# A change to a kernel

A Trainium2 kernel in raw Bass. Each change is traced through the code before it is run; then its result is given, and at the end why.

## The inputs

From the reference program:

~~~python
kernel_name = 'mk_xattn_ffn_d1_seqx_r4_d0751e'
_drawn_inputs = setup_inputs
def setup_inputs(seed: int=0):
    np.random.seed(seed)
    _w = jnp.asarray
    def _rec_inputs():
        import jax
        import jax.numpy as jnp
        _rk = jax.random.key(seed)
        x = -0.000125 + 0.9999 * jax.random.normal(jax.random.fold_in(_rk, 1), (16, 256, 256), jnp.float32)
        _lenS = 256 - jax.random.randint(jax.random.fold_in(_rk, 7), (16,), 0, max(1, 256 // 4) + 1, jnp.int32)
        _lenS2 = 256 - jax.random.randint(jax.random.fold_in(_rk, 8), (16,), 0, max(1, 256 // 4) + 1, jnp.int32)
        _ctx_1024P = jax.random.normal(jax.random.fold_in(_rk, 11), (16, 16, 256), jnp.float32)
        _ctx_1024c = jax.random.dirichlet(jax.random.fold_in(_rk, 511), 0.3 * jnp.ones((16,), jnp.float32), (16, 256))
        _ctx_1024t = jnp.einsum('bsk,bkd->bsd', _ctx_1024c, _ctx_1024P)
        _ctx_1024t = _ctx_1024t * jax.lax.rsqrt(jnp.mean(jnp.square(_ctx_1024t)) + 1e-12) * 0.953939
        ctx_1024 = -1.52775e-05 + 0.999936 * (_ctx_1024t + 0.3 * jax.random.normal(jax.random.fold_in(_rk, 611), (16, 256, 256), jnp.float32))
        return (x, ctx_1024)
    x, ctx_1024 = _rec_inputs()
    def _L0_xattn_setup():
        import jax, jax.numpy as jnp
        import numpy as np
        import math
        NHEADS = 16
        CAUSAL = True
        NEG_INF = -1e+18
        key = jax.random.key(seed)
        kq, kk, kv = jax.random.split(key, 3)
        B, S, D = (4, 2048, 256)
        q = jax.random.normal(kq, (B, S, D), dtype=jnp.float32)
        k = jax.random.normal(kk, (B, S, D), dtype=jnp.float32)
        v = jax.random.normal(kv, (B, S, D), dtype=jnp.float32)
        return {'q': q, 'k': k, 'v': v}
    _L0_xattn_all = _L0_xattn_setup()
    _L0_xattn_in = {k: v for k, v in _L0_xattn_all.items() if k in ()}
    del _L0_xattn_all
    def _L0_ffn_setup():
        import jax, jax.numpy as jnp
        import numpy as np
        B, S, D, H, E = (4, 512, 256, 1024, 8)
        key = jax.random.key(seed)
        ks = jax.random.split(key, 8)
        s_d = 1.0 / np.sqrt(D)
        s_h = 1.0 / np.sqrt(H)
        return {'x': jax.random.normal(ks[0], (B, S, D), dtype=jnp.float32), 'gate_w': jax.random.uniform(ks[1], (E, D), jnp.float32, -s_d, s_d), 'gate_b': jax.random.uniform(ks[2], (E,), jnp.float32, -s_d, s_d), 'w1': jax.random.uniform(ks[3], (E, H, D), jnp.float32, -s_d, s_d), 'b1': jax.random.uniform(ks[4], (E, H), jnp.float32, -s_d, s_d), 'w2': jax.random.uniform(ks[5], (E, D, H), jnp.float32, -s_h, s_h), 'b2': jax.random.uniform(ks[6], (E, D), jnp.float32, -s_h, s_h)}
    _L0_ffn_all = _L0_ffn_setup()
    _L0_ffn_in = {k: v for k, v in _L0_ffn_all.items() if k in ('gate_w', 'gate_b', 'w1', 'b1', 'w2', 'b2')}
    del _L0_ffn_all
    return {'x': x, 'ctx_1024': ctx_1024, 'L0_ffn_gate_w': _L0_ffn_in['gate_w'], 'L0_ffn_gate_b': _L0_ffn_in['gate_b'], 'L0_ffn_w1': _L0_ffn_in['w1'], 'L0_ffn_b1': _L0_ffn_in['b1'], 'L0_ffn_w2': _L0_ffn_in['w2'], 'L0_ffn_b2': _L0_ffn_in['b2']}
def setup_inputs(seed=0):
    import zlib
    import numpy as np
    out = dict(_drawn_inputs(seed))
    spreads = {}
    factors = {'L0_ffn_b1': 5.159, 'L0_ffn_b2': 4.053}
    for name, (base, spread) in spreads.items():
        noise = np.random.default_rng([zlib.crc32(name.encode()), seed]).standard_normal(out[name].shape)
        drawn = base * np.exp(spread * noise) if base else spread * noise
        out[name] = jnp.asarray(drawn.astype(out[name].dtype))
    for name, factor in factors.items():
        out[name] = (out[name] * factor).astype(out[name].dtype)
    return out
~~~

## The kernel

This version passes the check below.

~~~python
from contextlib import ExitStack
import numpy as np
import concourse.bass as bass
from concourse import mybir
F32 = mybir.dt.float32
F16 = mybir.dt.float16
BF16 = mybir.dt.bfloat16
I32 = mybir.dt.int32
ALU = mybir.AluOpType
ACT = mybir.ActivationFunctionType
AX_X = mybir.AxisListType.X
P = 128
HEADS = 16
EPS = 1e-5
MASKED = -4e18
W_SCALE = 64.0
G = 2
SKIPPED_ROW = 1 << 20
class Mark:
    def __init__(self, sem, value, at):
        self.sem, self.value, self.at = sem, value, at
class Queue:
    def __init__(self, sem):
        self.sem, self.steps, self.count, self.free = sem, [], 0, 0.0
    def run(self, engine):
        waited = {}
        for marks, issue, sem, inc in self.steps:
            for m in marks:
                if waited.get(m.sem, 0) < m.value:
                    engine.wait_ge(m.sem, m.value)
                    waited[m.sem] = m.value
            issue(engine).then_inc(sem, inc)
class Op:
    def __init__(self, queue, waits, issue, us, name=None, dma=None, kbytes=0):
        self.queue, self.waits, self.issue, self.us, self.name = queue, waits, issue, us, name
        self.dma, self.kbytes = dma, kbytes
class Order:
    WAKE = 0.13
    def __init__(self):
        self.marks, self.dma_free = {}, 0.0
    def start(self, op):
        at = op.queue.free
        for w in op.waits:
            if w is None:
                continue
            if not isinstance(w, Mark):
                if w[1] < 0:
                    continue
                if w not in self.marks:
                    return None
                w = self.marks[w]
            at = max(at, w.at + self.WAKE)
        return at
    def commit(self, op, at):
        marks = [w if isinstance(w, Mark) else self.marks[w] for w in op.waits
                 if w is not None and (isinstance(w, Mark) or w[1] >= 0)]
        q = op.queue
        q.free = at + op.us
        if op.dma:
            sem, value = op.dma
            q.steps.append((marks, op.issue, sem, 16))
            self.dma_free = max(self.dma_free, q.free + 0.8) + op.kbytes / 350.0
            m = Mark(sem, value, self.dma_free + 1.7)
        else:
            q.count += 1
            q.steps.append((marks, op.issue, q.sem, 1))
            m = Mark(q.sem, q.count, q.free)
        if op.name:
            self.marks[op.name] = m
        return m
    def merge(self, lanes):
        backs, lanes = zip(*lanes)
        wanted = [next(lane, None) for lane in lanes]
        while any(wanted):
            ready = [(self.start(op), n) for n, op in enumerate(wanted) if op is not None]
            ready = [(at + backs[n], n, at) for at, n in ready if at is not None]
            if not ready:
                raise RuntimeError(f"every lane waits: {[(n, o.name, o.waits) for n, o in enumerate(wanted) if o]}")
            _, n, at = min(ready)
            m = self.commit(wanted[n], at)
            try:
                wanted[n] = lanes[n].send(m)
            except StopIteration:
                wanted[n] = None
def xattn_moe_kernel(nc, x, ctx_in, gate_w, gate_b, w1, b1, w2, b2, out):
    T, D = x.shape
    E = gate_b.shape[1]
    H = w1.shape[2] * P // D
    HD = D // HEADS
    KD, KH = D // P, H // P
    NT = T // P
    NG = NT // G
    BANDS = HEADS // 2
    NTILES = NT + E - 1
    STRIDE = T + 2 * P
    ROW = D + 4
    HALF = 512
    SCALE = 1.0 / float(np.sqrt(HD))
    WC = H
    CHUNKS = 2 * E * KD * H // WC
    assert KD * H == KH * D
    dve_us = lambda n: 0.065 + n / 960
    act_us = lambda n: 0.21 + n / 1200
    pool_us = lambda n: 0.1 + n * 0.0021
    pe_us = lambda n: max(n, 64) / 2400 + 0.003
    pe32_us = lambda n: max(0.213, 4 * n / 2400)
    def band_size(b):
        return 2 * G * (2 * b + 2) * HD
    sorted_rows = nc.dram_tensor("sorted_rows", [E * STRIDE, ROW], F32).ap()
    BLOCKS = H // HALF + 1
    bias_rows = nc.dram_tensor("bias_rows", [E, BLOCKS * 3, HALF], BF16).ap()
    stack = ExitStack()
    with stack:
        def sb(name, shape, dt=F32):
            return stack.enter_context(nc.sbuf_tensor(name, shape, dt))
        def ps(name):
            return stack.enter_context(nc.psum_tensor(name, [P, HALF], F32))
        def sem(name):
            return stack.enter_context(nc.semaphore(name))
        ident = sb("ident", [P, P])
        minus_ident = sb("minus_ident", [P, P], F16)
        before = sb("before", [P, P], BF16)
        ones_bf = sb("ones_bf", [P, P], BF16)
        ones_row = sb("ones_row", [1, P])
        minus_half = sb("minus_half", [P, G])
        first_wins = sb("first_wins", [P, G, E])
        region = sb("region", [P, G, E])
        gate_sb = sb("gate_sb", [P, KD, E])
        gate_b_sb = sb("gate_b_sb", [1, E])
        w1_hi, w1_lo, w2_hi, w2_lo = [sb(n, [P, E * KD * H], F16) for n in ("w1_hi", "w1_lo", "w2_hi", "w2_lo")]
        XR = 4
        x_sb = sb("x_sb", [P, XR, G * D])
        c_sb = sb("c_sb", [P, 2, G * D])
        vt_sb = sb("vt_sb", [P, 2, G * D])
        q_sb = sb("q_sb", [P, G * D])
        a_sb = sb("a_sb", [P, 2, G * D])
        s_sb = sb("s_sb", [P, G * D])
        d_sb = sb("d_sb", [P, G * D])
        o_sb = sb("o_sb", [P, G * D])
        DVE_BANDS = tuple(reversed(range(BANDS - 2)))
        TOP = 4
        TQ = HEADS - TOP
        TC = TOP * G * HEADS
        PR = 2
        prod = sb("prod", [P, PR, band_size(DVE_BANDS[0])])
        pprod = sb("pprod", [P, 2, TC * HD])
        passed = sb("passed", [P, G, D], BF16)
        xstat = sb("xstat", [P, 2, 4, G])
        rowmax = sb("rowmax", [P, 2, HEADS * G])
        rowsum = sb("rowsum", [P, 2, HEADS * G])
        pay = sb("pay", [P, 2, G, ROW])
        stat1 = sb("stat1", [P, 2, 4, G])
        xn1 = sb("xn1", [P, G * D])
        route = sb("route", [P, 6, G * E])
        top = sb("top", [P, 2, G])
        onehot = sb("onehot", [P, NT, E], BF16)
        seen = sb("seen", [P, NT + 1, E], BF16)
        slot_f = sb("slot_f", [P, G])
        slot_i = sb("slot_i", [P, 2, G], I32)
        used = sb("used", [1, E])
        left = sb("left", [1, E])
        pick_hot = sb("pick_hot", [1, E])
        pick_v = sb("pick_v", [1, 4])
        plan = sb("plan", [1, NTILES], I32)
        count_i = sb("count_i", [1, E], I32)
        FR = 4
        rows = sb("rows", [P, FR, ROW])
        brow = sb("brow", [BLOCKS * 3, 2, HALF], BF16)
        block_sum = sb("block_sum", [BLOCKS * 3, BLOCKS, P], BF16)
        xn2 = sb("xn2", [P, D])
        xt_hi = sb("xt_hi", [P, D], F16)
        xt_lo = sb("xt_lo", [P, D], F16)
        h_parts = sb("h_parts", [P, 2 * 2 * H], F16)
        h_hi = [h_parts[:, n * 2 * H:n * 2 * H + H] for n in range(2)]
        h_lo = [h_parts[:, n * 2 * H + H:(n + 1) * 2 * H] for n in range(2)]
        w_in = [h_parts[:, n * 2 * WC:(n + 1) * 2 * WC].bitcast(F32) for n in range(2)]
        q_ps, a_ps, r_ps, m_ps, h0_ps, h1_ps, y_bank, top_ps = [ps(n) for n in
            ("q_ps", "a_ps", "r_ps", "m_ps", "h0_ps", "h1_ps", "y_ps", "top_ps")]
        h_ps = (h0_ps, h1_ps)
        xt2_ps, y_ps = m_ps[:, 0:D], y_bank[:, 0:D]
        LG = r_ps[:, 0:G * E]
        RK = r_ps[:, G * E:2 * G * E]
        CN = r_ps[:, 2 * G * E:2 * G * E + E]
        pe, act, dve, pool, sp = [Queue(sem(n)) for n in ("s_pe", "s_act", "s_dve", "s_pool", "s_sp")]
        s_x = [sem(f"s_x{n}") for n in range(XR)]
        s_c = [sem(f"s_c{n}") for n in range(2)]
        s_w = [sem(f"s_w{n}") for n in range(2)]
        s_gate, s_bias_in, s_bias_out, s_fill = [sem(n) for n in ("s_gate", "s_bias_in", "s_bias_out", "s_fill")]
        s_scatter = [sem(f"s_scatter{n}") for n in range(2)]
        s_rows = [sem(f"s_rows{n}") for n in range(FR)]
        s_brow = [sem(f"s_brow{n}") for n in range(2)]
        s_out = [sem(f"s_out{n}") for n in range(FR)]
        x_v = x.rearrange("(i p g) d -> i p (g d)", p=P, g=G)
        c_v = ctx_in.rearrange("(i p g) d -> i p (g d)", p=P, g=G)
        KB_GROUP = P * G * D * 4 / 1024
        def load_x():
            for i in range(NG):
                r = i % XR
                yield Op(sp, [("x1", i - XR)], lambda e, i=i, r=r: e.dma_start(x_sb[:, r, :], x_v[i]),
                         0.5, ("x", i), (s_x[r], 16 * (i // XR + 1)), KB_GROUP)
        def load_context():
            for i in range(NG):
                c = i % 2
                yield Op(sp, [("qk", i - 2), ("qk_pool", i - 2), ("vt", i - 2)],
                         lambda e, i=i, c=c: e.dma_start(c_sb[:, c, :], c_v[i]),
                         0.5, ("c", i), (s_c[c], 16 * (i // 2 + 1)), KB_GROUP)
        def weights():
            def load(n):
                src = (w1, w2)[n % 2].rearrange("p e w -> p (e w)")[:, n // 2 * WC:(n // 2 + 1) * WC]
                return Op(sp, [("weight_lo", n - 2, WC // HALF - 1)], lambda e: e.dma_start(w_in[n % 2], src),
                          0.5, ("weight_in", n), (s_w[n % 2], 16 * (n // 2 + 1)), P * WC * 4 / 1024)
            yield load(0)
            yield load(1)
            for n in range(CHUNKS):
                at = n // 2 * WC
                hi, lo = ((w1_hi, w1_lo), (w2_hi, w2_lo))[n % 2]
                high = yield Op(act, [("weight_in", n)], lambda e, n=n, hi=hi, at=at: e.activation(
                    hi[:, at:at + WC], w_in[n % 2], ACT.Copy, scale=W_SCALE), act_us(WC))
                if n % 2:
                    yield Op(dve, [high], lambda e, n=n, hi=hi, lo=lo, at=at: e.scalar_tensor_tensor(
                        out=lo[:, at:at + WC], in0=w_in[n % 2], scalar=W_SCALE, in1=hi[:, at:at + WC],
                        op0=ALU.mult, op1=ALU.subtract), dve_us(WC), ("weight_lo", n, WC // HALF - 1))
                    if n + 2 < CHUNKS:
                        yield load(n + 2)
                    continue
                for c in range(WC // HALF):
                    cols = slice(at + c * HALF, at + (c + 1) * HALF)
                    yield Op(pe, [("weight_in", n), ("weight_lo", n - 2, c), ("ident", 0)],
                             lambda e, n=n, c=c: e.matmul(
                                 h_ps[c][:], ident[:], w_in[n % 2][:, c * HALF:(c + 1) * HALF],
                                 start=True, stop=False), pe32_us(HALF))
                    k = yield Op(pe, [high, ("minus_ident", 0)], lambda e, c=c, hi=hi, cols=cols: e.matmul(
                        h_ps[c][:], minus_ident[:], hi[:, cols], start=False, stop=True), pe_us(HALF))
                    yield Op(act, [k], lambda e, c=c, lo=lo, cols=cols: e.activation(
                        lo[:, cols], h_ps[c][:], ACT.Copy, scale=W_SCALE),
                             act_us(HALF), ("weight_lo", n, c))
                if n + 2 < CHUNKS:
                    yield load(n + 2)
            M["weights", 0] = M["weight_lo", CHUNKS - 1, WC // HALF - 1]
            M["weights", 1] = M["weight_lo", CHUNKS - 2, WC // HALF - 1]
        def small_constants():
            k = yield Op(pool, [], lambda e: e.memset(ident[:], 1.0), 0.2)
            yield Op(pool, [k], lambda e: e.affine_select(
                out=ident[:], in_=ident[:], compare_op=ALU.is_equal, fill=0.0, base=0,
                pattern=[[-1, P]], channel_multiplier=1), 0.25, ("ident", 0))
            yield Op(pool, [("ident", 0)], lambda e: e.tensor_scalar(
                minus_ident[:], ident[:], -1.0 / W_SCALE, 0.0, ALU.mult, ALU.add), 0.25, ("minus_ident", 0))
            k = yield Op(pool, [], lambda e: e.memset(ones_bf[:], 1.0), 0.2)
            yield Op(pool, [k], lambda e: e.affine_select(
                out=before[:], in_=ones_bf[:], compare_op=ALU.is_gt, fill=0.0, base=0,
                pattern=[[1, P]], channel_multiplier=-1), 0.25, ("before", 0))
            yield Op(pool, [], lambda e: e.memset(minus_half[:], -0.5), 0.1, ("minus_half", 0))
            k = yield Op(pool, [], lambda e: e.memset(block_sum[:], 1.0), 0.3)
            k = yield Op(pool, [k], lambda e: e.affine_select(
                out=block_sum[:], in_=block_sum[:], compare_op=ALU.is_ge, fill=0.0, base=0,
                pattern=[[-3, BLOCKS], [0, P]], channel_multiplier=1), 0.5)
            yield Op(pool, [k], lambda e: e.affine_select(
                out=block_sum[:], in_=block_sum[:], compare_op=ALU.is_ge, fill=0.0, base=2,
                pattern=[[3, BLOCKS], [0, P]], channel_multiplier=-1), 0.5, ("block_sum", 0))
            yield Op(dve, [], lambda e: e.memset(s_sb[:], MASKED), 0.6, ("masked", 0))
            yield Op(dve, [], lambda e: e.memset(seen[:, 0, :], 0.0), 0.1)
            yield Op(dve, [], lambda e: e.memset(ones_row[:], 1.0), 0.1)
            for n in range(E):
                yield Op(dve, [], lambda e, n=n: e.memset(first_wins[:, :, n], float(E - n)), 0.1)
                yield Op(dve, [], lambda e, n=n: e.memset(region[:, :, n], float(n * STRIDE)), 0.1)
                yield Op(dve, [], lambda e, n=n: e.memset(used[:, n:n + 1], float(E - 1 - n) / E), 0.1,
                         ("tables", 0) if n == E - 1 else None)
        BW = BLOCKS * HALF
        setup = pprod[0:E].rearrange("p a b -> p (a b)")
        bias_wide = setup[:, 0:BW]
        bias_parts = setup[:, BW:BW + 3 * BW // 2].bitcast(BF16).rearrange("p (n w) -> p n w", n=3)
        def small_inputs():
            z = yield Op(dve, [], lambda e: e.memset(bias_wide[:, H + D:], 0.0), 0.1)
            yield Op(sp, [], lambda e: e.dma_start(bias_wide[:, 0:H], b1), 0.5, None, (s_bias_in, 32), 32)
            k = yield Op(sp, [], lambda e: e.dma_start(bias_wide[:, H:H + D], b2), 0.5, None, (s_bias_in, 32), 8)
            yield Op(sp, [], lambda e: e.dma_start(gate_sb[:], gate_w), 0.5, None, (s_gate, 32), 8)
            yield Op(sp, [], lambda e: e.dma_start(gate_b_sb[:], gate_b), 0.5, ("gate", 0), (s_gate, 32), 1)
            us = dve_us(BW)
            k = yield Op(dve, [k], lambda e: e.tensor_scalar(
                bias_wide[:, 0:H], bias_wide[:, 0:H], W_SCALE, None, ALU.mult), us)
            k = yield Op(dve, [k], lambda e: e.tensor_scalar(
                bias_wide[:, H:H + D], bias_wide[:, H:H + D], W_SCALE * W_SCALE, None, ALU.mult), us)
            for n in range(3):
                k = yield Op(dve, [k], lambda e, n=n: e.tensor_copy(bias_parts[:, n, :], bias_wide), us)
                if n < 2:
                    k = yield Op(dve, [k], lambda e, n=n: e.tensor_tensor(
                        bias_wide, bias_wide, bias_parts[:, n, :], ALU.subtract), us)
            for n in range(3):
                yield Op(sp, [k], lambda e, n=n: e.dma_start(
                    bias_rows.rearrange("e (c n) w -> e c n w", n=3)[:, :, n, :],
                    bias_parts[:, n, :].rearrange("e (c w) -> e c w", c=BLOCKS)),
                         0.5, ("bias_rows", 0), (s_bias_out, 48), 8)
        def ln_stats(src, st, passed, waits):
            for g in range(G):
                k = yield Op(act, waits, lambda e, g=g: e.activation(
                    passed(g), src(g), ACT.Identity, accum_out=st[:, 0, g:g + 1]), act_us(D) + 0.09)
            k = yield Op(pool, [k], lambda e: e.tensor_scalar(
                st[:, 0, :], st[:, 0, :], -1.0 / D, 0.0, ALU.mult, ALU.add), 0.16)
            for g in range(G):
                k2 = yield Op(act, [k], lambda e, g=g: e.activation(
                    passed(g), src(g), ACT.Square, bias=st[:, 0, g:g + 1], accum_out=st[:, 1, g:g + 1]),
                    act_us(D) + 0.09)
            k = yield Op(pool, [k2], lambda e: e.tensor_scalar(
                st[:, 1, :], st[:, 1, :], 1.0 / D, EPS, ALU.mult, ALU.add), 0.16)
            return k
        def x_stats():
            for i in range(NG):
                st = xstat[:, i % 2]
                x_g = lambda g, i=i: x_sb[:, i % XR, g * D:(g + 1) * D]
                k = yield from ln_stats(x_g, st, lambda g: passed[:, g],
                                        [("x", i), ("q_psum", i - 2), ("q", i - 2), ("q_shift", i - 1)])
                k = yield Op(pool, [k, ("minus_half", 0)], lambda e, st=st: e.tensor_tensor(
                    st[:, 2, :], st[:, 1, :], minus_half[:], ALU.pow), 0.63)
                yield Op(pool, [k], lambda e, st=st: e.tensor_tensor(
                    st[:, 3, :], st[:, 0, :], st[:, 2, :], ALU.mult), 0.15, ("q_shift", i))
        def queries(dst, name, frees):
            for i in range(NG):
                st = xstat[:, i % 2]
                for g in range(G):
                    o = dst.rearrange("p (h g d) -> p g h d", h=HEADS, g=G)[:, g]
                    s = x_sb[:, i % XR, g * D:(g + 1) * D].rearrange("p (h d) -> p h d", h=HEADS)
                    yield Op(act, [("q_shift", i)] + frees(i), lambda e, g=g, o=o, s=s, st=st: e.activation(
                        o, s, ACT.Identity, scale=st[:, 2, g:g + 1], bias=st[:, 3, g:g + 1]),
                        act_us(D) + 0.1, (name, i) if g == G - 1 else None)
        def turned_values():
            for i in range(NG):
                v = c_sb[:, i % 2, :].rearrange("p (g k d) -> p g d k", g=G, k=HEADS)
                o = vt_sb[:, i % 2, :].rearrange("p (g d k) -> p g d k", g=G, k=HEADS)
                for g in range(G):
                    yield Op(act, [("c", i), ("pv", i - 2), ("pv_pool", i - 2)],
                             lambda e, g=g, o=o, v=v: e.copy(o[:, g], v[:, g]), act_us(D),
                             ("vt", i) if g == G - 1 else None)
        def qk_operands(b, q, c):
            K = 2 * b + 2
            q_ = q[:, 2 * b * G * HD:(2 * b + 2) * G * HD].rearrange("p (qg d) -> p qg d", d=HD)
            c_ = c.rearrange("p (g k d) -> p g (k d)", g=G, k=HEADS)[:, :, 0:K * HD]
            return (q_.unsqueeze(2).to_broadcast([P, 2 * G, K, HD]),
                    c_.unsqueeze(1).to_broadcast([P, 2, G, K * HD]))
        def pv_operands(b, a, v):
            K = 2 * b + 2
            a_ = a[:, 2 * b * G * HEADS:(2 * b + 2) * G * HEADS].rearrange("p (qg k) -> p qg k", k=HEADS)[:, :, 0:K]
            v_ = v.rearrange("p (gd k) -> p gd k", k=HEADS)[:, :, 0:K]
            return (a_.unsqueeze(2).to_broadcast([P, 2 * G, HD, K]),
                    v_.unsqueeze(1).to_broadcast([P, 2, G * HD, K]))
        def product(kind, i, b, dst, waits, name):
            n, K = band_size(b), 2 * b + 2
            if kind == "qk":
                in0, in1 = qk_operands(b, q_ps[:], c_sb[:, i % 2, :])
                o = dst[:, 0:n].rearrange("p (qg k d) -> p qg k d", qg=2 * G, k=K)
            else:
                in0, in1 = pv_operands(b, a_ps[:], vt_sb[:, i % 2, :])
                o = dst[:, 0:n].rearrange("p (qg d k) -> p qg d k", qg=2 * G, k=K)
            return Op(dve, waits, lambda e: e.tensor_tensor(o, in0, in1, ALU.mult), dve_us(n), name)
        def band_sum(kind, i, b, src, waits, name):
            n, K = band_size(b), 2 * b + 2
            if kind == "qk":
                o = s_sb[:, 2 * b * G * HEADS:(2 * b + 2) * G * HEADS] \
                    .rearrange("p (qg k) -> p qg k", k=HEADS)[:, :, 0:K]
                v = src[:, 0:n].rearrange("p (qg k d) -> p qg k d", k=K, d=HD)
            else:
                o = o_sb[:, 2 * b * G * HD:(2 * b + 2) * G * HD]
                v = src[:, 0:n].rearrange("p (qgd k) -> p qgd k", k=K)
            return Op(dve, waits, lambda e: e.tensor_reduce(o, v, AX_X, ALU.add), dve_us(n), name)
        def top_products():
            def one(kind, i):
                if kind == "qk":
                    ready, dst = [("q", i), ("c", i), ("bias_rows", 0)], pprod[:, 0, :]
                    fixed = q_sb[:, TQ * G * HD:].rearrange("p (q g d) -> p q g d", q=TOP, g=G)
                    moving = c_sb[:, i % 2, :].rearrange("p (g kd) -> p g kd", g=G)
                else:
                    ready, dst = [("a", i), ("vt", i), ("bias_rows", 0)], pprod[:, 1, :]
                    fixed = a_sb[:, i % 2, TQ * G * HEADS:].rearrange("p (q g k) -> p q g k", q=TOP, g=G)
                    moving = vt_sb[:, i % 2, :].rearrange("p (g dk) -> p g dk", g=G)
                o = dst.rearrange("p (qg m n) -> p qg m n", qg=TOP * G, m=HEADS)
                fixed = fixed.rearrange("p q g n -> p (q g) n").unsqueeze(2).to_broadcast([P, TOP * G, HEADS, HD])
                moving = moving.unsqueeze(1).to_broadcast([P, TOP, G, HEADS * HD])
                return Op(pool, ready + [(kind + "_top_added", i - 1)],
                          lambda e: e.tensor_tensor(o, fixed, moving, ALU.mult), pool_us(TC * HD), (kind + "_pool", i))
            yield one("qk", 0)
            for i in range(NG):
                if i + 1 < NG:
                    yield one("qk", i + 1)
                yield one("pv", i)
        def top_sums():
            def one(kind, i, bank_read):
                src = pprod[:, ("qk", "pv").index(kind), :].rearrange("p (c n) -> p c n", n=HD)
                acc = top_ps[:, ("qk", "pv").index(kind) * TC:][:, 0:TC]
                for n in range(HD):
                    yield Op(pe, [(kind + "_pool", i), bank_read, ("ident", 0)],
                             lambda e, n=n: e.matmul(acc, ident[:], src[:, :, n], start=n == 0, stop=n == HD - 1),
                             pe32_us(TC), (kind + "_top_added", i) if n == HD - 1 else None)
                free, dst = [(("minus_max", i - 1), s_sb), (("attended", i - 1), o_sb)][kind == "pv"]
                return (yield Op(act, [(kind + "_top_added", i), free, ("masked", 0)],
                                 lambda e: e.copy(dst[:, TQ * G * HEADS:], acc), act_us(TC), (kind + "_top", i)))
            k = yield from one("qk", 0, None)
            for i in range(NG):
                if i + 1 < NG:
                    k = yield from one("qk", i + 1, k)
                k = yield from one("pv", i, k)
        prod_free = [None] * PR
        prod_next = [0]
        def vector_bands(kind, i):
            if kind == "qk":
                ready, free = [("q_psum", i), ("c", i)], [("minus_max", i - 1), ("masked", 0)]
            else:
                ready, free = [("a_psum", i), ("vt", i)], [("attended", i - 1)]
            behind = None
            for b in DVE_BANDS + (None,):
                if b is not None:
                    r = prod_next[0] % PR
                    prod_next[0] += 1
                    k = yield product(kind, i, b, prod[:, r, :], ready + [prod_free[r]],
                                      (kind, i) if b == DVE_BANDS[-1] else None)
                if behind:
                    pb, pr, pk = behind
                    prod_free[pr] = yield band_sum(kind, i, pb, prod[:, pr, :], [pk] + free, (kind + "_sum", i, pb))
                behind = (b, r, k)
        def attention():
            for i in range(NG + 1):
                if i < NG:
                    yield from vector_bands("qk", i)
                    sums = [("qk_sum", i, b) for b in DVE_BANDS] + [("qk_top", i)]
                    s = s_sb[:]
                    corner = bass.AP(tensor=s.tensor, offset=s.offset + 1, ap=[
                        list(s.ap[0]), [2 * G * HEADS + 2, BANDS], [HEADS, G]])
                    k = yield Op(dve, sums, lambda e, corner=corner: e.memset(corner, MASKED), 0.08)
                    for q in range(TQ, HEADS - 2, 2):
                        late = s[:, q * G * HEADS:(q + 2) * G * HEADS] \
                            .rearrange("p (qg k) -> p qg k", k=HEADS)[:, :, q + 2:]
                        k = yield Op(dve, [("qk_top", i)], lambda e, late=late: e.memset(late, MASKED), 0.08)
                    yield Op(dve, [k, ("minus_max", i - 2)], lambda e, i=i: e.tensor_reduce(
                        rowmax[:, i % 2, :], s_sb[:].rearrange("p (qg k) -> p qg k", k=HEADS), AX_X, ALU.max),
                        dve_us(G * D), ("max", i))
                if i > 0:
                    j = i - 1
                    yield Op(dve, [("a", j), ("attended", j - 2)], lambda e, j=j: e.tensor_reduce(
                        rowsum[:, j % 2, :], a_sb[:, j % 2, :].rearrange("p (qg k) -> p qg k", k=HEADS),
                        AX_X, ALU.add), dve_us(G * D), ("sum", j))
                    yield from vector_bands("pv", j)
                    yield Op(dve, [("sum", j)], lambda e, j=j: e.reciprocal(
                        rowsum[:, j % 2, :], rowsum[:, j % 2, :]), 0.27, ("inverse", j))
        def softmax():
            for i in range(NG):
                st = s_sb[:].rearrange("p (qg k) -> p qg k", k=HEADS)
                mx = rowmax[:, i % 2, :].unsqueeze(2).to_broadcast([P, HEADS * G, HEADS])
                dt = d_sb[:].rearrange("p (qg k) -> p qg k", k=HEADS)
                yield Op(pool, [("max", i), ("a", i - 1), ("a_psum", i - 1)],
                         lambda e, st=st, mx=mx, dt=dt: e.tensor_tensor(dt, st, mx, ALU.subtract),
                         pool_us(G * D), ("minus_max", i))
                yield Op(act, [("minus_max", i), ("pv_pool", i - 2), ("sum", i - 2)],
                         lambda e, i=i: e.activation(a_sb[:, i % 2, :], d_sb[:], ACT.Exp, scale=SCALE),
                         act_us(G * D), ("a", i))
                yield Op(act, [("minus_max", i), ("pv", i - 1)],
                         lambda e: e.activation(a_ps[:], d_sb[:], ACT.Exp, scale=SCALE),
                         act_us(G * D), ("a_psum", i))
        def residual(i):
            r = i % 2
            o = o_sb[:].rearrange("p (qg d) -> p qg d", d=HD)
            inv = rowsum[:, r, :].unsqueeze(2).to_broadcast([P, HEADS * G, HD])
            k = yield Op(pool, [("inverse", i), ("pv_top", i)] + [("pv_sum", i, b) for b in DVE_BANDS],
                         lambda e: e.tensor_tensor(o, o, inv, ALU.mult), pool_us(G * D))
            for g in range(G):
                xo = x_sb[:, i % XR, g * D:(g + 1) * D].rearrange("p (q d) -> p q d", q=HEADS)
                oo = o_sb[:].rearrange("p (q g d) -> p g q d", q=HEADS, g=G)[:, g]
                po = pay[:, r, g, 0:D].rearrange("p (q d) -> p q d", q=HEADS)
                yield Op(pool, [k, ("scatter", i - 2), ("q", i), ("q_psum", i)],
                         lambda e, xo=xo, oo=oo, po=po: e.tensor_tensor(po, xo, oo, ALU.add),
                         pool_us(D), ("x1", i) if g == G - 1 else None)
            M["attended", i] = M["x1", i]
        def row_tails(i):
            r = i % 2
            yield Op(pool, [("scatter", i - 2)], lambda e: e.iota(
                pay[:, r, :, :].bitcast(I32)[:, :, D + 2], pattern=[[1, G]], base=i * P * G, channel_multiplier=G),
                0.08, ("ids", i))
            yield Op(pool, [("scatter", i - 2)], lambda e: e.memset(pay[:, r, :, D + 3], 0.0), 0.04, ("pad", i))
        def gate(i):
            r = i % 2
            st = stat1[:, r]
            k = yield from ln_stats(lambda g: pay[:, r, g, 0:D], st, lambda g: xn1[:, g * D:(g + 1) * D],
                                    [("x1", i), ("logits", i - 1)])
            k = yield Op(pool, [k, ("minus_half", 0)], lambda e: e.tensor_tensor(
                pay[:, r, :, D + 1], st[:, 1, :], minus_half[:], ALU.pow), 0.63)
            shift = yield Op(pool, [k], lambda e: e.tensor_tensor(
                pay[:, r, :, D], st[:, 0, :], pay[:, r, :, D + 1], ALU.mult), 0.15, ("ln1_shift", i))
            for g in range(G):
                k = yield Op(act, [shift, ("logits", i - 1)], lambda e, g=g: e.activation(
                    xn1[:, g * D:(g + 1) * D], pay[:, r, g, 0:D], ACT.Identity,
                    scale=pay[:, r, g, D + 1:D + 2], bias=pay[:, r, g, D:D + 1]), act_us(D) + 0.1, ("xn1", i))
            for n in range(G * KD):
                k2 = yield Op(pe, [k, ("ident", 0), ("slots", i - 1),
                                     ("pick", picks_after(i - 1) - 1)], lambda e, n=n: e.transpose(
                    r_ps[:, n * P:(n + 1) * P], xn1[:, n * P:(n + 1) * P], ident[:]), 0.21)
            k = yield Op(act, [k2], lambda e: e.copy(xn1[:], r_ps[:]), act_us(G * D))
            for g in range(G):
                o = LG[:, g * E:(g + 1) * E]
                for k_ in range(KD):
                    n = g * KD + k_
                    yield Op(pe, [k, ("gate", 0)], lambda e, n=n, k_=k_, o=o: e.matmul(
                        o, xn1[:, n * P:(n + 1) * P], gate_sb[:, k_, :], start=(k_ == 0), stop=False), 0.43)
                yield Op(pe, [("tables", 0)], lambda e, o=o: e.matmul(
                    o, ones_row[:], gate_b_sb[:], start=False, stop=True), 0.43, ("logits", i) if g == G - 1 else None)
        def choose(i):
            v = [route[:, n, :].rearrange("p (g e) -> p g e", g=G) for n in range(6)]
            lg = LG.rearrange("p (g e) -> p g e", g=G)
            bc = lambda n: top[:, n, :].unsqueeze(2).to_broadcast([P, G, E])
            oh = onehot[:, i * G:(i + 1) * G, :]
            k = yield Op(dve, [("logits", i)], lambda e: e.tensor_reduce(top[:, 0, :], lg, AX_X, ALU.max), 0.08)
            k = yield Op(dve, [k], lambda e: e.tensor_tensor(v[0], lg, bc(0), ALU.is_ge), 0.08)
            k = yield Op(dve, [k, ("tables", 0)], lambda e: e.tensor_tensor(v[1], v[0], first_wins[:], ALU.mult), 0.08)
            k = yield Op(dve, [k], lambda e: e.tensor_reduce(top[:, 1, :], v[1], AX_X, ALU.max), 0.08)
            k = yield Op(dve, [k], lambda e: e.tensor_tensor(oh, v[1], bc(1), ALU.is_equal), 0.08, ("hot", i))
            for n in range(i * G, (i + 1) * G):
                k = yield Op(dve, [k], lambda e, n=n: e.tensor_tensor(
                    seen[:, n + 1, :], seen[:, n, :], onehot[:, n, :], ALU.add), 0.08,
                    ("seen", i) if n == (i + 1) * G - 1 else None)
        def rank(i):
            for g in range(G):
                n = i * G + g
                o = RK[:, g * E:(g + 1) * E]
                yield Op(pe, [("hot", i), ("before", 0)], lambda e, n=n, o=o: e.matmul(
                    o, before[:], onehot[:, n, :], start=True, stop=False), 0.06)
                yield Op(pe, [("seen", i)], lambda e, n=n, o=o: e.matmul(
                    o, ones_bf[:], seen[:, n, :], start=False, stop=True), 0.06)
            yield Op(pe, [], lambda e: e.matmul(CN, ones_bf[:], seen[:, (i + 1) * G, :], start=True, stop=True),
                     0.06, ("ranked", i))
        def scatter(i):
            r = i % 2
            v = [route[:, n, :].rearrange("p (g e) -> p g e", g=G) for n in range(6)]
            rk = RK.rearrange("p (g e) -> p g e", g=G)
            k = yield Op(dve, [("ranked", i)], lambda e: e.tensor_tensor(v[2], rk, region[:], ALU.add), 0.08)
            k = yield Op(dve, [k], lambda e: e.tensor_tensor(
                v[3], v[2], onehot[:, i * G:(i + 1) * G, :], ALU.mult), 0.08)
            k = yield Op(dve, [k], lambda e: e.tensor_reduce(slot_f[:], v[3], AX_X, ALU.add), 0.08)
            k = yield Op(dve, [k, ("scatter", i - 2)], lambda e: e.tensor_copy(slot_i[:, r, :], slot_f[:]),
                         0.08, ("slots", i))
            for g in range(G):
                yield Op(pool, [k, ("ids", i), ("pad", i), ("ln1_shift", i), ("x1", i)],
                         lambda e, g=g: e.indirect_dma_start(
                             out=sorted_rows, out_offset=bass.IndirectOffsetOnAxis(ap=slot_i[:, r, g:g + 1], axis=0),
                             in_=pay[:, r, g, :], in_offset=None, bounds_check=E * STRIDE - 1, oob_is_err=False),
                         1.04, ("scatter", i) if g == G - 1 else None, (s_scatter[r], 16 * G * (i // 2 + 1)), 130)
        def picks_after(i):
            n = (i + 1) * G * P - E * (P - 1)
            return NTILES if i == NG - 1 else max(0, (n - 1) // P + 1)
        group_of = {}
        for i in range(NG):
            for j in range(picks_after(i - 1), picks_after(i)):
                group_of[j] = i
        def pick(j, i):
            k = yield Op(dve, [("ranked", i), ("tables", 0), ("pick", j - 1), ("plan", j - 1)],
                         lambda e: e.tensor_tensor_reduce(
                             left[:], CN[0:1, :], used[:], 1.0, -1e9, ALU.add, ALU.max, pick_v[:, 0:1]), 0.09)
            k = yield Op(dve, [k], lambda e: e.tensor_scalar(
                pick_hot[:], left[:], pick_v[:, 0:1], None, ALU.is_equal), 0.13)
            k = yield Op(dve, [k], lambda e: e.tensor_tensor_reduce(
                left[:], pick_hot[:], used[:], 1.0, 0.0, ALU.mult, ALU.add, pick_v[:, 1:2]), 0.09)
            yield Op(dve, [k], lambda e: e.tensor_scalar(
                plan[:, j:j + 1], pick_v[:, 1:2], -float(E), float(E - 1), ALU.mult, ALU.add), 0.07, ("plan", j))
            yield Op(dve, [k], lambda e: e.scalar_tensor_tensor(
                out=used[:], in0=pick_hot[:], scalar=-float(P), in1=used[:], op0=ALU.mult, op1=ALU.add),
                0.08, ("pick", j))
        def fill():
            filler = prod[:, 0, 0:2 * ROW].rearrange("p (r c) -> p r c", r=2)
            k = yield Op(dve, [("ranked", NG - 1)], lambda e: e.tensor_copy(count_i[:], CN[0:1, :]), 0.08)
            k2 = yield Op(pool, [("pv_sum", NG - 1, b) for b in DVE_BANDS],
                          lambda e: e.memset(filler, 0.0), 0.6)
            k2 = yield Op(pool, [k2], lambda e: e.memset(filler.bitcast(I32)[:, :, D + 2], SKIPPED_ROW), 0.1)
            for n in range(E):
                def issue(eng, n=n):
                    count = eng.value_load(count_i[0:1, n:n + 1], min_val=0, max_val=T)
                    row = nc.snap(count + n * STRIDE, min_val=0, max_val=E * STRIDE - 2 * P)
                    return eng.dma_start(
                        sorted_rows[bass.ds(row, 2 * P), :].rearrange("(p r) c -> p r c", r=2), filler)
                yield Op(sp, [k, k2], issue, 0.6, ("filled", 0), (s_fill, 16 * E), 260)
        def residuals():
            for i in range(NG):
                yield from residual(i)
                yield from row_tails(i)
        def gates():
            for i in range(NG):
                yield from gate(i)
        def routing():
            for i in range(NG):
                yield from choose(i)
                yield from rank(i)
                yield from scatter(i)
        def picks():
            for i in range(NG):
                for j in range(picks_after(i - 1), picks_after(i)):
                    yield from pick(j, i)
        def fetch():
            for j in range(NTILES):
                r, i = j % FR, group_of[j]
                waits = [("plan", j), ("scatter", i), ("scatter", i - 1), ("stored", j - FR)]
                if i == NG - 1:
                    waits.append(("filled", 0))
                def issue_rows(eng, j=j, r=r):
                    u = eng.value_load(plan[0:1, j:j + 1], min_val=0, max_val=E * (T + P))
                    row = nc.snap((u & (E - 1)) * STRIDE + (u >> (E.bit_length() - 1)),
                                  min_val=0, max_val=E * STRIDE - P)
                    return eng.dma_start(rows[:, r, :], sorted_rows[bass.ds(row, P), :])
                def issue_bias(eng, j=j, r=r):
                    u = eng.value_load(plan[0:1, j:j + 1], min_val=0, max_val=E * (T + P))
                    e_ = nc.snap(u & (E - 1), min_val=0, max_val=E - 1)
                    return eng.dma_start(brow[:, j % 2, :].unsqueeze(1), bias_rows[bass.ds(e_, 1), :, :]
                                         .rearrange("e r w -> r e w"))
                yield Op(sp, waits, issue_rows, 0.7, ("rows", j), (s_rows[r], 16 * (j // FR + 1)), 130)
                yield Op(sp, [("plan", j), ("bias_rows", 0), ("down_bias", j - 2)], issue_bias, 0.6,
                         ("brow", j), (s_brow[j % 2], 16 * (j // 2 + 1)), 8)
        def expert_inputs():
            for j in range(NTILES):
                r = j % FR
                k = yield Op(act, [("rows", j), ("expert_t", j - 1)], lambda e, r=r: e.activation(
                    xn2[:], rows[:, r, 0:D], ACT.Identity, scale=rows[:, r, D + 1:D + 2], bias=rows[:, r, D:D + 1]),
                    act_us(D) + 0.1)
                for k_ in range(KD):
                    k2 = yield Op(pe, [k, ("xt_lo", j - 1), ("ident", 0)], lambda e, k_=k_: e.transpose(
                        xt2_ps[:, k_ * P:(k_ + 1) * P], xn2[:, k_ * P:(k_ + 1) * P], ident[:]),
                        0.21, ("expert_t", j) if k_ == KD - 1 else None)
                k = yield Op(act, [k2, ("up", j - 1)], lambda e: e.copy(xt_hi[:], xt2_ps), act_us(D), ("xt_hi", j))
                yield Op(dve, [k, ("up", j - 1)], lambda e: e.tensor_tensor(
                    xt_lo[:], xt2_ps, xt_hi[:], ALU.subtract), dve_us(D), ("xt_lo", j))
        weights_at = {}
        def up(j):
            def first(eng):
                u = eng.value_load(plan[0:1, j:j + 1], min_val=0, max_val=E * (T + P))
                weights_at[j] = nc.snap((u & (E - 1)) * (KD * H), min_val=0, max_val=(E - 1) * KD * H)
                return eng.matmul(h_ps[0][:, 0:P], brow[:, j % 2, 0:P], block_sum[:, 0, :], start=True, stop=False)
            for n in range(KH):
                c, at = n * P // HALF, n * P % HALF
                o = h_ps[c][:, at:at + P]
                if n == 0:
                    yield Op(pe, [("xt_lo", j), ("xt_hi", j), ("brow", j), ("weights", 0), ("weights", 1), ("plan", j), ("block_sum", 0),
                                  ("h_lo", j - 1, 0)], first, 0.3)
                else:
                    yield Op(pe, [("h_lo", j - 1, c)], lambda e, o=o, c=c, at=at: e.matmul(
                        o, brow[:, j % 2, at:at + P], block_sum[:, c, :], start=True, stop=False), pe_us(P))
                for k_ in range(KD):
                    for w, xt in ((w1_hi, xt_hi), (w1_hi, xt_lo), (w1_lo, xt_hi)):
                        last = k_ == KD - 1 and w is w1_lo
                        name = ("up_part", j, c) if last and (n + 1) * P % HALF == 0 else None
                        k = yield Op(pe, [], lambda e, o=o, n=n, k_=k_, w=w, xt=xt, last=last: e.matmul(
                            o, w[:, bass.ds(weights_at[j] + (k_ * H + n * P), P)],
                            xt[:, k_ * P:(k_ + 1) * P], start=False, stop=last), pe_us(P), name)
            M["up", j] = k
        def down(j):
            yield Op(pe, [("y", j - 1), ("h_lo", j, 0)], lambda e: e.matmul(
                y_ps, block_sum[:, BLOCKS - 1, :], brow[:, j % 2, 0:D], start=True, stop=False), pe_us(D), ("down_bias", j))
            for n in range(KH):
                for h, w in ((h_hi, w2_hi), (h_hi, w2_lo), (h_lo, w2_hi)):
                    last = n == KH - 1 and h is h_lo
                    yield Op(pe, [("h_lo", j, n * P // HALF)], lambda e, n=n, h=h, w=w, last=last: e.matmul(
                        y_ps, h[j % 2][:, n * P:(n + 1) * P], w[:, bass.ds(weights_at[j] + n * D, D)],
                        start=False, stop=last), pe_us(D), ("down", j) if last else None)
        def ups():
            for j in range(NTILES):
                yield from up(j)
        def downs():
            for j in range(NTILES):
                yield from down(j)
        def relus():
            for j in range(NTILES):
                for c in range(H // HALF):
                    cols = slice(c * HALF, (c + 1) * HALF)
                    k = yield Op(act, [("up_part", j, c), ("down", j - 2), ("weights", 0), ("weights", 1)],
                                 lambda e, j=j, c=c, cols=cols: e.activation(h_hi[j % 2][:, cols], h_ps[c][:], ACT.Relu),
                                 act_us(HALF))
                    yield Op(dve, [k, ("down", j - 2)], lambda e, j=j, c=c, cols=cols: e.scalar_tensor_tensor(
                        out=h_lo[j % 2][:, cols], in0=h_ps[c][:], scalar=0.0, in1=h_hi[j % 2][:, cols],
                        op0=ALU.max, op1=ALU.subtract), dve_us(HALF), ("h_lo", j, c))
        def results():
            for j in range(NTILES):
                r = j % FR
                k = yield Op(dve, [("down", j)], lambda e, r=r: e.scalar_tensor_tensor(
                    out=rows[:, r, 0:D], in0=y_ps, scalar=1.0 / (W_SCALE * W_SCALE), in1=rows[:, r, 0:D],
                    op0=ALU.mult, op1=ALU.add), dve_us(D), ("y", j))
                yield Op(pool, [k], lambda e, r=r: e.indirect_dma_start(
                    out=out, out_offset=bass.IndirectOffsetOnAxis(
                        ap=rows[:, r, :].bitcast(I32)[:, D + 2:D + 3], axis=0),
                    in_=rows[:, r, 0:D], in_offset=None, bounds_check=T - 1, oob_is_err=False),
                    1.04, ("stored", j), (s_out[r], 16 * (j // FR + 1)), 128)
        order = Order()
        M = order.marks
        order.merge([
            (0.0, load_x()), (0.0, load_context()), (0.0, small_constants()), (0.0, small_inputs()),
            (0.0, fill()), (0.0, residuals()), (0.0, gates()), (0.0, routing()), (0.0, picks()), (0.0, fetch()), (0.0, results()), (0.0, expert_inputs()), (0.0, relus()),
            (0.0, downs()), (0.0, ups()), (0.0, softmax()), (0.0, x_stats()),
            (0.0, queries(q_ps[:], "q_psum", lambda i: [("qk", i - 1)])),
            (0.0, queries(q_sb[:], "q", lambda i: [("qk_pool", i - 1)])),
            (0.0, turned_values()), (0.0, top_products()), (0.0, top_sums()), (0.0, attention()), (-2.0, weights()),
        ])
        block = stack.enter_context(nc.Block())
        @block.sync
        def _(eng):
            sp.run(eng)
            for r in range(FR):
                eng.wait_ge(s_out[r], 16 * ((NTILES - r + FR - 1) // FR))
        @block.scalar
        def _(eng):
            act.run(eng)
        @block.vector
        def _(eng):
            dve.run(eng)
        @block.gpsimd
        def _(eng):
            pool.run(eng)
        @block.tensor
        def _(eng):
            pe.run(eng)
def kernel(x, ctx_1024, L0_ffn_gate_w, L0_ffn_gate_b, L0_ffn_w1, L0_ffn_b1, L0_ffn_w2, L0_ffn_b2):
    import concourse.bacc as bacc
    from concourse.bass_utils import run_bass_kernel_spmd
    B, S, D = x.shape
    E, H, _ = L0_ffn_w1.shape
    lay = np.ascontiguousarray
    arrays = {
        "x": lay(x).reshape(B * S, D),
        "ctx": lay(ctx_1024).reshape(B * S, D),
        "gate_w": lay(np.transpose(np.reshape(L0_ffn_gate_w, (E, D // P, P)), (2, 1, 0))),
        "gate_b": lay(np.reshape(L0_ffn_gate_b, (1, E))),
        "w1": lay(np.transpose(np.reshape(L0_ffn_w1, (E, H, D // P, P)), (3, 0, 2, 1))).reshape(P, E, (D // P) * H),
        "b1": lay(L0_ffn_b1),
        "w2": lay(np.transpose(np.reshape(L0_ffn_w2, (E, D, H // P, P)), (3, 0, 2, 1))).reshape(P, E, (H // P) * D),
        "b2": lay(L0_ffn_b2),
    }
    nc = bacc.Bacc("TRN2", target_bir_lowering=False, num_devices=1)
    args = [nc.dram_tensor(n, a.shape, mybir.dt.from_np(a.dtype), kind="ExternalInput").ap() for n, a in arrays.items()]
    res = nc.dram_tensor("result", (B * S, D), F32, kind="ExternalOutput").ap()
    xattn_moe_kernel(nc, *args, res)
    got = run_bass_kernel_spmd(nc, [arrays], core_ids=[0])
    return got.results[0]["result"].reshape(B, S, D)
~~~

## The check

Each version is built for the chip and then run in the instruction-level simulator with its race detector on. The run must end, and the outputs must be finite and agree with the reference within bounds. A version can fail by a data race, a semaphore race, a deadlock, NaN or inf, wrong values, a read of memory that it has not written, or a refusal by the build. The simulator fills memory that was never written with NaN and refuses most reads of bytes that still belong to an earlier tile.

## Change 1, to the kernel above

~~~diff
--- before.py
+++ after.py
@@ -137,12 +137,12 @@
         s_sb = sb("s_sb", [P, G * D])
         d_sb = sb("d_sb", [P, G * D])
         o_sb = sb("o_sb", [P, G * D])
-        DVE_BANDS = tuple(reversed(range(BANDS - 2)))
+        DVE_BANDS = (5, 0, 4, 1, 3, 2)
+        PLACE = {5: (0, 3), 0: (768, 2), 4: (896, 2), 1: (0, 5), 3: (256, 5), 2: (768, 4)}
         TOP = 4
         TQ = HEADS - TOP
         TC = TOP * G * HEADS
-        PR = 2
-        prod = sb("prod", [P, PR, band_size(DVE_BANDS[0])])
+        prod = sb("prod", [P, max(at + band_size(b) for b, (at, _) in PLACE.items())])
         pprod = sb("pprod", [P, 2, TC * HD])
         passed = sb("passed", [P, G, D], BF16)
         xstat = sb("xstat", [P, 2, 4, G])
@@ -397,8 +397,7 @@
                 if i + 1 < NG:
                     k = yield from one("qk", i + 1, k)
                 k = yield from one("pv", i, k)
-        prod_free = [None] * PR
-        prod_next = [0]
+        summed = {}
         def vector_bands(kind, i):
             if kind == "qk":
                 ready, free = [("q_psum", i), ("c", i)], [("minus_max", i - 1), ("masked", 0)]
@@ -407,14 +406,13 @@
             behind = None
             for b in DVE_BANDS + (None,):
                 if b is not None:
-                    r = prod_next[0] % PR
-                    prod_next[0] += 1
-                    k = yield product(kind, i, b, prod[:, r, :], ready + [prod_free[r]],
+                    k = yield product(kind, i, b, prod[:, PLACE[b][0]:], ready + [summed.get(PLACE[b][1])],
                                       (kind, i) if b == DVE_BANDS[-1] else None)
                 if behind:
-                    pb, pr, pk = behind
-                    prod_free[pr] = yield band_sum(kind, i, pb, prod[:, pr, :], [pk] + free, (kind + "_sum", i, pb))
-                behind = (b, r, k)
+                    pb, pk = behind
+                    summed[pb] = yield band_sum(kind, i, pb, prod[:, PLACE[pb][0]:], [pk] + free,
+                                                (kind + "_sum", i, pb))
+                behind = (b, k)
         def attention():
             for i in range(NG + 1):
                 if i < NG:
@@ -560,7 +558,7 @@
                 out=used[:], in0=pick_hot[:], scalar=-float(P), in1=used[:], op0=ALU.mult, op1=ALU.add),
                 0.08, ("pick", j))
         def fill():
-            filler = prod[:, 0, 0:2 * ROW].rearrange("p (r c) -> p r c", r=2)
+            filler = prod[:, 0:2 * ROW].rearrange("p (r c) -> p r c", r=2)
             k = yield Op(dve, [("ranked", NG - 1)], lambda e: e.tensor_copy(count_i[:], CN[0:1, :]), 0.08)
             k2 = yield Op(pool, [("pv_sum", NG - 1, b) for b in DVE_BANDS],
                           lambda e: e.memset(filler, 0.0), 0.6)
~~~

### Trace

1. The diff, hunk by hunk.
- Hunk 1: `DVE_BANDS` goes from (5,4,3,2,1,0) to (5,0,4,1,3,2). New table `PLACE` gives each band an offset and a predecessor band. `PR` is removed, and `prod` becomes a 2-D fp32 tile.
- Hunk 2: `prod_free` and `prod_next` are replaced by the dict `summed`.
- Hunk 3: a product writes `prod[:, PLACE[b][0]:]` and waits on `summed.get(PLACE[b][1])`. A sum reads the same offset and stores its mark in `summed[pb]`. All on the vector queue, semaphore `s_dve`.
- Hunk 4: `filler` becomes `prod[:, 0:2 * ROW]`.

2. Sizes. D=256, HD=16, G=2, BANDS=8, NG=16. `band_size(b)` = 4·(2b+2)·16 = 128(b+1). The ranges in elements:
- b5: [0,768)
- b0: [768,896)
- b4: [896,1536)
- b1: [0,256)
- b3: [256,768)
- b2: [768,1152)

The maximum is 1536, equal to the old 2×768, so SBUF use is unchanged. Every `dst[:, 0:n]` lies inside the tile. The operands stay fp32 SBUF slices at element-aligned offsets, with one PSUM input per product as before.

3. How waits are emitted. `Queue.run` issues `wait_ge` only when `waited.get(m.sem, 0) < m.value`, and every vector op does `then_inc(s_dve, 1)`. The Trainium skill, "PSUM — Partial Sum Buffer", states that the VectorE queue is strict FIFO and that an increment attached to an engine instruction fires on completion. A wait for `s_dve >= n` is met once n vector ops have completed. With a FIFO queue those are the first n, so waiting on a later mark covers earlier ones. Queue order alone is not taken as protection: the Trainium skill, "VectorE: DVE Perf Modes", warns that a same-engine read-after-write without a semaphore reads stale data. Each overlap below therefore needs a wait.

4. Order within one call of `vector_bands`: P5; P0, S5; P4, S0; P1, S4; P3, S1; P2, S3; S2. In each trip the product comes first, then the sum of the band behind. `lanes[n].send(m)` returns the mark, so `summed[pb]` is set as soon as that sum is committed. Calls follow each other in the single lane `attention`: qk0, qk1, pv0, qk2, pv1, …, qk15, pv14, pv15. A primed name below means the previous call.

5. Read after write. Each sum waits on `[pk]`, its own product's mark. Does another product overwrite the range between a product and its sum?
- Between P5 and S5 lies P0, [768,896) against [0,768): disjoint.
- Between P0 and S0 lies P4, which starts at 896: disjoint.
- Between P4 and S4 lies P1, [0,256): disjoint.
- Between P1 and S1 lies P3, which starts at 256: disjoint.
- Between P3 and S3 lies P2, which starts at 768: disjoint.
- P2 to S2 has only S3 between.

Each sum therefore reads exactly what its product wrote, with no unwritten bytes.

6. Write after read, product by product, for a middle call.
- P5 [0,768) overlaps b1 and b3. It waits `summed[3]` = S3'. S1' and S5' precede S3' in the queue, so they are covered.
- P0 [768,896) overlaps b2. It waits `summed[2]` = S2', the last reader.
- P4 [896,1536) overlaps b2 on [896,1152) and b4. It waits `summed[2]`; S2 of this call does not exist yet, so this is S2', which follows S4'.
- P1 [0,256) overlaps b5. It waits `summed[5]`, and S5 of this call was committed in trip 2, two trips before P1.
- P3 [256,768) overlaps b5 and waits on the same S5.
- P2 [768,1152) overlaps b0 on [768,896) and b4 on [896,1152). It waits `summed[4]`, the S4 of this call from trip 4. Is S0 covered? S0 was committed in trip 3 with a lower `s_dve` count than S4, so the wait includes it.

7. Write after write. Each earlier product has a lower count than its own sum, and step 6 shows that sum waited for. All product-on-product overlaps are ordered through the same waits.

8. First call, qk0. `summed.get(3)` and `summed.get(2)` return None; `start` and `commit` both skip None. P5, P0 and P4 touch fresh disjoint bytes. P1, P3 and P2 already find S5 and S4 in the dict. For the last call, pv15, the waits are as in step 6.

9. The removed waits. Old products waited on the sum two products back. Did that carry any other protection? Inputs are guarded by `ready`: `("q_psum", i), ("c", i)` or `("a_psum", i), ("vt", i)`, on every product. Sum outputs are guarded by `free`, on every sum. Sums of different bands write disjoint parts of `s_sb` and `o_sb`, indexed by b and not by order. The corner `memset` waits on all `qk_sum` marks. None of this leans on `prod_free`.

10. The name `(kind, i)` goes to the product with `b == DVE_BANDS[-1]`, now b=2. That is still the last product of the call, so its count exceeds those of the other five. The waits `("qk", i - 1)` before rewriting `q_ps`, `("pv", i - 1)` before `a_ps`, `("qk", i - 2)` before `c_sb` and `("pv", i - 2)` before `vt_sb` still cover every product. No ScalarE write meets a VectorE read in those PSUM banks. In the closing trip `behind = (None, k)` is assigned and never used.

11. The band set is still {0..5}; heads 12 to 15 come from the top path with `TQ` = 12. Each band's arithmetic is unchanged, so the values are identical.

12. `filler`, [0,520), is the same bytes as before. The GpSimd `memset` waits on `("pv_sum", NG - 1, b)` for all six bands, the last vector accesses to `prod`. The second `memset` waits on `k2`, and the DMAs wait on `[k, k2]`.

13. Deadlock. The new waits are `Mark` objects of ops already committed on the same queue, so they are always met by earlier instructions. The reorder can shift the greedy interleave of other lanes. `commit` only accepts an op whose marks exist, so the commit order likely stays a valid global order. Could the shift expose an access ordered only by chance? The cost estimates per call sum to the same total. The vector memsets of `bias_wide[:, H + D:]`, `seen` and `ones_row` come from setup lanes listed before `attention`, ready at time 0. The unused mark `z` has a lower count than the `tensor_scalar` mark that the later `tensor_copy` waits on. This risk remains small but is not excluded by enumeration.

14. Weighing. No fault is found in space, bounds, values or ordering. The riskiest new access is P2 writing [768,896) over the bytes S0 read, with no direct wait on S0. It is closed by `summed.get(PLACE[b][1])` with `2: (768, 4)`, since S4 follows S0 on `s_dve`. The version is expected to pass.

Verdict before the run: it passes the check (chance of passing: 90 in 100).

### Result

The version failed with a data race.

~~~text
RaceCondition: Single-core race (core 0)
READ(brow) without proper synchronization with prior op WRITE(brow) that updates s_brow0 to 160, but this READ only waited on s_brow0 >= 144. The prior op is SDMA packets on HWDGE queue of SP (qSPDynamicHW) engines 0,1,2,3,4,5,6,7,8 (#108 on engine 0).
Prior Instruction I-1057 :  SP DMACopy out=[dt.bfloat16@brow_set:[[1024, 9], [1, 512]], R64[SP_bcreg0_lo:SP_bcreg0_hi]] in=[dt.bfloat16@bias_rows_set:R[SP_tmp_1055][[512, 9], [1, 512]], R64[SP_bcreg0_lo:SP_bcreg0_hi]] queue=qSPDynamicHW mode=Copy oob_is_err=True cce_op=AluOpType.bypass single_packet=False ant_dge_precooked=True  update:S[s_brow0]+=16
Current Instruction I-11151 :  PE Matmult out=[dt.float32@h1_ps_set+384:[[512, 128], [1, 128]]] in=[dt.bfloat16@block_sum_set+128:[[384, 9], [1, 128]], dt.bfloat16@brow_set+384:[[1024, 9], [1, 128]]] start_tensor_calc=True stop_tensor_calc=False tile_size=(32, 128) tile_position=(0, 0)  update:S[s_pe]++1
~~~

## Trying a fix

`s_brow0 >= 144` is bias fetch j=16; 160 is the fetch for j=18, prior instruction I-1057, into the same `brow` slot. I-11151 writes `h1_ps` at +384 from `brow` at +384: the bias matmul n=7 of `up(16)`. The refill waits on `("down_bias", j - 2)`. That matmul needs `("y", j - 1)` and `("h_lo", j, 0)`, thus only the first half of `up`. `downs` and `ups` are separate lanes, so it may precede the second half's bias reads. The new `DVE_BANDS` order and its `summed` waits likely shifted the greedy merge; the missing wait is older. The refill must follow both readers. Adding `("up", j - 2)` there supplies that; delaying `down_bias` would also restrict the TensorE order. The other buffer reuses show no such gap.

~~~diff
--- before.py
+++ after.py
@@ -604,5 +604,5 @@
                                          .rearrange("e r w -> r e w"))
                 yield Op(sp, waits, issue_rows, 0.7, ("rows", j), (s_rows[r], 16 * (j // FR + 1)), 130)
-                yield Op(sp, [("plan", j), ("bias_rows", 0), ("down_bias", j - 2)], issue_bias, 0.6,
+                yield Op(sp, [("plan", j), ("bias_rows", 0), ("down_bias", j - 2), ("up", j - 2)], issue_bias, 0.6,
                          ("brow", j), (s_brow[j % 2], 16 * (j // 2 + 1)), 8)
         def expert_inputs():
~~~

`M["up", j]` marks the last matmul of `up(j)`, so its `s_pe` count covers all eight bias reads, while `down_bias` covers the remaining reader. No cycle arises: `up(16)` needs fetches through 16 only, and negative indices are skipped. No memory or semaphore count changes. The extra wait can shift the merge again and expose another order that held by chance; the reuse waits of the other buffers look complete, so passing is likely. Chance of passing: 88 in 100.

The patched version passed the check.

The run confirms the cure: with `("up", j - 2)` beside `("down_bias", j - 2)`, the refill follows both readers, and no second fault appeared; the patched version was not run on a chip. All of change 1 stays. What is given up is the overlap of a bias refill with the six matmuls of `up(j - 2)` behind its last bias read. How the merge shifted was a guess at an unprinted queue order, rightly marked likely.

## Why change 1 failed

The rule comes from the code and the message: a refill must be ordered after every reader of the slot. Before change 1, likely only the interleave protected these lines. The Trainium skill, "PSUM — Partial Sum Buffer", states that matmuls complete in program order, so the mark of the last matmul of `up` covers its bias reads. On a chip, tile 16 could read tile 18's bias, wrong where the experts differ.

The trace in hindsight. Step 13 asked "Could the shift expose an access ordered only by chance?" and ended with "This risk remains small but is not excluded by enumeration." It leaned on equal cost totals per call, and checked only setup memsets. No step visited `fetch`, `up` or `down`. Step 14 then found no fault in ordering, which was true of `prod` but not of the whole kernel.

Listing the readers of `brow` against the waits of `issue_bias` shows the gap. The estimates show how thin the order was. `down_bias` can be ready 1.625 µs after `("up_part", j, 0)`: three `WAKE` of 0.13, plus 0.637 and 0.598. The n = 7 bias matmul can start 21 × 0.0563 = 1.18 µs after it. About 0.44 µs of other PE work can flip the order; one gate matmul is put at 0.43, and `downs` wins ties over `ups`.

Steps 2 to 12 on `prod` hold, and the patched version keeps those lines.

To carry over. Where a kernel's queue order comes from a greedy merge of time estimates, any change to waits or op order can reshuffle other lanes. List the readers of each reused slot, and check that the refill's waits, directly or through the earlier work they cover, put it after the last reader in every lane.
